# A change to a kernel

A Trainium2 kernel in raw Bass. Each change is traced through the code before it is run; then its result is given, and at the end why.

## The inputs

From the reference program:

~~~python
kernel_name = 'mk_sandwich_d1_jaxref_r8_de2e92'
_drawn_inputs = setup_inputs
def setup_inputs(seed: int=0):
    np.random.seed(seed)
    _w = jnp.asarray
    def _L0_attn_setup():
        import jax, jax.numpy as jnp
        import numpy as np
        DIM = 128
        HEADS = 16
        DIM_HEAD = 64
        SCALE = DIM_HEAD ** (-0.5)
        def _split_heads(t):
            b, n, _ = t.shape
            return t.reshape(b, n, HEADS, DIM_HEAD).transpose(0, 2, 1, 3)
        key = jax.random.key(seed)
        ks = jax.random.split(key, 7)
        init = lambda k, shape: jax.random.normal(k, shape, dtype=jnp.float32) * shape[0] ** (-0.5)
        return {'x': jax.random.normal(ks[0], (4, 512, DIM), dtype=jnp.float32), 'Wq': init(ks[1], (DIM, HEADS * DIM_HEAD)), 'Wk': init(ks[2], (DIM, HEADS * DIM_HEAD)), 'Wv': init(ks[3], (DIM, HEADS * DIM_HEAD)), 'Wg': init(ks[4], (DIM, HEADS * DIM_HEAD)), 'bg': jnp.zeros((HEADS * DIM_HEAD,), dtype=jnp.float32), 'Wo': init(ks[5], (HEADS * DIM_HEAD, DIM))}
    _L0_attn_in = _L0_attn_setup()
    def _L0_ffn_setup():
        import jax, jax.numpy as jnp
        import numpy as np
        DIM = 128
        def _reference_tuple_inner(x, W_r, W_k, W_v, mu_r, mu_k):
            B, T, C = x.shape
            x_prev = jnp.concatenate([jnp.zeros((B, 1, C), x.dtype), x[:, :-1, :]], axis=1)
            xr = mu_r * x + (1.0 - mu_r) * x_prev
            xk = mu_k * x + (1.0 - mu_k) * x_prev
            r = jax.nn.sigmoid(jnp.einsum('btc,dc->btd', xr, W_r))
            k = jnp.einsum('btc,dc->btd', xk, W_k)
            k_act = jnp.square(jax.nn.relu(k))
            out = r * jnp.einsum('btc,dc->btd', k_act, W_v)
            new_state = x[:, -1, :]
            return (out, new_state)
        key = jax.random.key(seed)
        ks = jax.random.split(key, 6)
        B, T, C = (8, 256, DIM)
        x = jax.random.normal(ks[0], (B, T, C), dtype=jnp.float32)
        s = 1.0 / np.sqrt(C)
        W_r = jax.random.uniform(ks[1], (C, C), jnp.float32, -s, s)
        W_k = jax.random.uniform(ks[2], (C, C), jnp.float32, -s, s)
        W_v = jax.random.uniform(ks[3], (C, C), jnp.float32, -s, s)
        mu_r = jax.random.uniform(ks[4], (C,), jnp.float32)
        mu_k = jax.random.uniform(ks[5], (C,), jnp.float32)
        return {'x': x, 'W_r': W_r, 'W_k': W_k, 'W_v': W_v, 'mu_r': mu_r, 'mu_k': mu_k}
    _L0_ffn_in = _L0_ffn_setup()
    _d = {'L0_attn_x': _L0_attn_in['x'], 'L0_attn_Wq': _L0_attn_in['Wq'], 'L0_attn_Wk': _L0_attn_in['Wk'], 'L0_attn_Wv': _L0_attn_in['Wv'], 'L0_attn_Wg': _L0_attn_in['Wg'], 'L0_attn_bg': _L0_attn_in['bg'], 'L0_attn_Wo': _L0_attn_in['Wo'], 'L0_ffn_W_r': _L0_ffn_in['W_r'], 'L0_ffn_W_k': _L0_ffn_in['W_k'], 'L0_ffn_W_v': _L0_ffn_in['W_v'], 'L0_ffn_mu_r': _L0_ffn_in['mu_r'], 'L0_ffn_mu_k': _L0_ffn_in['mu_k']}
    _x0 = _d['L0_attn_x']
    _d['L0_attn_x'] = jax.random.normal(jax.random.fold_in(jax.random.key(seed), 1), (8, 512, 128), dtype=_x0.dtype)
    del _x0
    return _d
def setup_inputs(seed=0):
    import zlib
    import numpy as np
    out = dict(_drawn_inputs(seed))
    spreads = {'L0_attn_bg': (0.0, 0.329)}
    factors = {}
    for name, (base, spread) in spreads.items():
        noise = np.random.default_rng([zlib.crc32(name.encode()), seed]).standard_normal(out[name].shape)
        drawn = base * np.exp(spread * noise) if base else spread * noise
        out[name] = jnp.asarray(drawn.astype(out[name].dtype))
    for name, factor in factors.items():
        out[name] = (out[name] * factor).astype(out[name].dtype)
    return out
~~~

## The kernel

This version passes the check below. Parts that the changes do not touch are left out, as marked.

~~~python
from contextlib import ExitStack
import numpy as np
import concourse.bass as bass
from concourse import mybir
F32 = mybir.dt.float32
F32R = mybir.dt.float32r
ACT = mybir.ActivationFunctionType
ALU = mybir.AluOpType
P = 128
B, T, C = 8, 512, 128
H, D = 16, 64
HD = H * D
NT = T // P
NC = HD // P
NK = NT * HD // T
HALF = 512
PAIRS = NC // 2
DW = 32
KVW = D + 2
YB = 4
RING = 4
A_LAG = 3
WO_LAG = 2
EPS = 1e-5
KV_SCALE = 0.5 * D ** -0.5
def constants():
    p = np.arange(P)
    ident = np.eye(P)
# ... lines 29 to 39 left out
def sandwich(nc, x, Wq, Wk, Wv, Wg, bg, Wo, W_r, W_k, W_v, mu_r, mu_k, consts, out):
    with ExitStack() as ctx:
        def sb(name, shape, dt=F32):
            return ctx.enter_context(nc.sbuf_tensor(name, shape, dt))
        def sem(name):
            return ctx.enter_context(nc.semaphore(name))
        bank = [ctx.enter_context(nc.psum_tensor(f"bank{i}", [P, HALF], F32)) for i in range(8)]
# ... lines 47 to 51 left out
        dbank = bank[6]
        sbank = bank[7]
        cst = sb("cst", [P, P + NC * P + NC * DW + 2 * H])
        ident = cst[:, 0:P]
# ... lines 56 to 63 left out
        wm_t = sb("wm_t", [P, 3, C])
        mu = sb("mu", [P, 2])
        x_in = sb("x_in", [P, NT, C])
        x_res = sb("x_res", [P, NT, C])
# ... lines 68 to 85 left out
        def rows(n):
            return tail[:, n, :].rearrange("p (t c) -> p t c", c=C)
        attn_t, dx, xr, xk, r_t = (tail[:, n, :] for n in range(5))
        n1, x1, x2n = (rows(n) for n in range(5, 8))
# ... lines 90 to 92 left out
        stats1, mv1, rstd1 = sb("stats1", [P, NT, 6]), sb("mv1", [P, NT, 6]), sb("rstd1", [P, NT])
        stats2, mv2, rstd2 = sb("stats2", [P, NT, 6]), sb("mv2", [P, NT, 6]), sb("rstd2", [P, NT])
        stats3, mv3, rstd3 = sb("stats3", [P, NT, 6]), sb("mv3", [P, NT, 6]), sb("rstd3", [P, NT])
        nmr2, nmr3 = sb("nmr2", [P, NT]), sb("nmr3", [P, NT])
        x2t = sb("x2t", [P, T + 1])
        k_relu, k_act, mix_t = sb("k_relu", [P, T]), sb("k_act", [P, T]), sb("mix_t", [P, T])
        n3, y_out = sb("n3", [P, NT, C]), sb("y_out", [P, NT, C])
        power = sb("power", [P, NT])
        minus1 = sb("minus1", [P, 1])
        ld_w = {n: sem(f"ld_w{n}") for n in "kqgvo"}
        ld_cst, ld_mix, ld_x, ld_res, st_out = (sem(n) for n in ("ld_cst", "ld_mix", "ld_x", "ld_res", "st_out"))
        fills, w_cent, w_hi_ready, w_lo_ready = sem("fills"), sem("w_cent"), sem("w_hi_ready"), sem("w_lo_ready")
        wk_ready = sem("wk_ready")
        sel_ready, wv_ready, wm_tr, wm_ready = sem("sel_ready"), sem("wv_ready"), sem("wm_tr"), sem("wm_ready")
        st0, var0, rs0, xn_ready = sem("st0"), sem("var0"), sem("rs0"), sem("xn_ready")
        xnhi_ready, xnlo_ready, xt_tr = sem("xnhi_ready"), sem("xnlo_ready"), sem("xt_tr")
        xthi_ready, xtlo_ready = sem("xthi_ready"), sem("xtlo_ready")
        yk_ready, yq_ready, yg_ready, zb_ready = sem("yk_ready"), sem("yq_ready"), sem("yg_ready"), sem("zb_ready")
        ek_ready, eq_ready, th_ready = sem("ek_ready"), sem("eq_ready"), sem("th_ready")
        k_ready, khi_ready, klo_ready, k_used = sem("k_ready"), sem("khi_ready"), sem("klo_ready"), sem("k_used")
        q_ready, ktx_ready, ktv_ready, kv_ready = sem("q_ready"), sem("ktx_ready"), sem("ktv_ready"), sem("kv_ready")
        ksum_ready, den_ready, den_out, den_tr = sem("ksum_ready"), sem("den_ready"), sem("den_out"), sem("den_tr")
        zt_step, zt_ready, z_tr = sem("zt_step"), sem("zt_ready"), sem("z_tr")
        z_ready, num_ready, gz_ready, o_ready = sem("z_ready"), sem("num_ready"), sem("gz_ready"), sem("o_ready")
        ohi_ready, olo_ready, o_used, at_ready = sem("ohi_ready"), sem("olo_ready"), sem("o_used"), sem("at_ready")
        attn_tr, st1, var1, rs1, n1_ready = sem("attn_tr"), sem("st1"), sem("var1"), sem("rs1"), sem("n1_ready")
        x1_ready, st2, var2, rs2, x2n_ready = sem("x1_ready"), sem("st2"), sem("var2"), sem("rs2"), sem("x2n_ready")
        x2_tr, x2t_ready, dx_ready = sem("x2_tr"), sem("x2t_ready"), sem("dx_ready")
        xr_ready, xk_ready, mr_ready, mk_ready = sem("xr_ready"), sem("xk_ready"), sem("mr_ready"), sem("mk_ready")
        rt_ready, relu_ready, kact_ready, mv_ready = sem("rt_ready"), sem("relu_ready"), sem("kact_ready"), sem("mv_ready")
        mix_ready, mix_tr, st3, var3 = sem("mix_ready"), sem("mix_tr"), sem("st3"), sem("var3")
        nmr2_ready = sem("nmr2_ready")
        rs3, nmr3_ready, n3_ready, y_ready = sem("rs3"), sem("nmr3_ready"), sem("n3_ready"), sem("y_ready")
        def need(eng, s, b, per, n):
            if isinstance(b, int) and b * per + n <= 0:
                return
            eng.wait_ge(s, b * per + n)
        x_v = x.rearrange("b (t p) c -> b p t c", p=P)
        out_v = out.rearrange("b (t p) c -> b p t c", p=P)
        block = ctx.enter_context(nc.Block())
        @block.sync
        def _(sp):
            def load_centred(n, w):
                sp.dma_start(w_f[n][0:112, :], w[0:112, :]).then_inc(ld_w[n], 16)
                sp.dma_start(w_f[n][112:127, :], w[112:127, :]).then_inc(ld_w[n], 16)
                last = w[C - 1:C, :]
                sp.dma_start(w_last[n][0:112, :], last.to_broadcast([112, HD])).then_inc(ld_w[n], 16)
                sp.dma_start(w_last[n][112:127, :], last.to_broadcast([15, HD])).then_inc(ld_w[n], 16)
            sp.dma_start(x_in[:, :, :], x_v[0]).then_inc(ld_x, 16)
            sp.wait_ge(fills, 1)
            load_centred("k", Wk)
            sp.dma_start(cst[:, :], consts).then_inc(ld_cst, 16)
            load_centred("q", Wq)
            load_centred("v", Wv)
            load_centred("g", Wg)
            sp.dma_start(w_f["g"][C - 1:C, :], bg.rearrange("(a n) -> a n", a=1)).then_inc(ld_w["g"], 16)
            sp.dma_start(wo_f.rearrange("p (j n) -> p j n", j=NC),
                         Wo.rearrange("(j p) n -> p j n", p=P)).then_inc(ld_w["o"], 16)
            for n, w in enumerate((W_r, W_k, W_v)):
                sp.dma_start(wm_raw[:, n, :], w).then_inc(ld_mix, 16)
            for n, m in enumerate((mu_r, mu_k)):
                sp.dma_start(mu[:, n:n + 1], m.rearrange("(c a) -> c a", a=1)).then_inc(ld_mix, 16)
            def body(b, one, two, ahead):
                if ahead:
                    need(sp, xn_ready, b, NT, NT)
                    sp.dma_start(x_in[:, :, :], x_v[b + 1]).then_inc(ld_x, 16)
                if one:
                    need(sp, x1_ready, b, 1, -1)
                    sp.dma_start(x_res[:, :, :], x_v[b - 1]).then_inc(ld_res, 16)
                if two:
                    need(sp, y_ready, b, 1, -1)
                    sp.dma_start(out_v[b - 2], y_out[:, :, :]).then_inc(st_out, 16)
            body(0, False, False, True)
            body(1, True, False, True)
            with sp.Fori(2, B - 1) as b:
                body(b, True, True, True)
            body(B - 1, True, True, False)
            body(B, True, True, False)
            sp.wait_ge(y_ready, B)
            sp.dma_start(out_v[B - 1], y_out[:, :, :]).then_inc(st_out, 16)
            sp.wait_ge(st_out, 16 * B)
        @block.tensor
        def _(pe):
            def split_matmul(dst, s_hi, s_lo, m_hi, m_lo, start=True, stop=True):
                pe.matmul(dst, s_hi, m_hi, start=start, stop=False)
                pe.matmul(dst, s_hi, m_lo, start=False, stop=False)
                return pe.matmul(dst, s_lo, m_hi, start=False, stop=stop)
            def transposes(src):
                for t in range(NT):
                    mm = pe.transpose(sbank[:, P * t:P * t + P], src(t), ident)
                return mm
            def transpose_x(b):
                need(pe, xn_ready, b, NT, NT)
                if isinstance(b, int) and b == 0:
                    pe.wait_ge(ld_cst, 16)
                transposes(lambda t: xn[:, t, :]).then_inc(xt_tr, 1)
            def project_k(b, i):
                t, half = i // 2, i % 2
                cols = slice(HALF * half, HALF * half + HALF)
# ... lines 192 to 215 left out
            def ktv(b, half):
                need(pe, ktx_ready, b, 2, half + 1)
                for pair in range(PAIRS * half, PAIRS * half + PAIRS):
                    for head in range(2):
                        h = 2 * pair + head
                        at = KVW * (pair % PAIRS)
                        mm = pe.matmul(abank[half][D * head:D * head + D, at:at + KVW],
                                       ktx[:, D * h:D * h + D], wv_aug[:, h, :], start=True, stop=True,
                                       tile_position=(0, D * head), skip_group_check=True)
                mm.then_inc(ktv_ready, 1)
            def project_q(b, c):
                if c < 2:
# ... lines 228 to 245 left out
            def denominators(b, half):
# ... lines 247 to 255 left out
                if half == 1:
                    mm.then_inc(den_ready, 1)
            def broadcast_z(b, c):
                if c == 0:
# ... lines 260 to 274 left out
            def project_out(b, c):
                if c == 0:
                    need(pe, z_ready, b, 1, 1)
                need(pe, ohi_ready, b, NC, c + 1)
                need(pe, olo_ready, b, NC, c + 1)
                rows = slice(P * c, P * c + P)
                split_matmul(dbank[:, :], w_hi["o"][:, rows], w_lo["o"][:, rows],
                             o_hi[:, c % RING, :], o_lo[:, c % RING, :],
                             start=c == 0, stop=c == NC - 1).then_inc(o_used, 1)
            def transpose_den(b):
                need(pe, den_out, b, 1, 1)
                for t in range(NT):
                    mm = pe.transpose(dbank[:, P * t:P * t + P], den[:, P * t:P * t + P], ident)
                mm.then_inc(den_tr, 1)
            def transpose_z(b):
                need(pe, zt_ready, b, 2, 2)
                for t in range(NT):
                    mm = pe.transpose(dbank[:, P * t:P * t + P], zt[:, t, :, :], ident)
                mm.then_inc(z_tr, 1)
            def tail_attn(b):
                need(pe, at_ready, b, 1, 1)
                need(pe, n3_ready, b, NT, 0)
                transposes(lambda t: attn_t[:, P * t:P * t + P]).then_inc(attn_tr, 1)
            def tail_x2(b, after):
                need(pe, x2n_ready, b, NT, NT)
                need(pe, xthi_ready, after, 1, 1)
                need(pe, xtlo_ready, after, 1, 1)
                transposes(lambda t: x2n[:, t, :]).then_inc(x2_tr, 1)
            def tail_r(b):
                need(pe, xr_ready, b, 1, 1)
                pe.matmul(sbank[:, :], wm_t[:, 0, :], xr, start=True, stop=True).then_inc(mr_ready, 1)
            def tail_k(b):
                need(pe, xk_ready, b, 1, 1)
                need(pe, rt_ready, b, 1, 1)
                pe.matmul(sbank[:, :], wm_t[:, 1, :], xk, start=True, stop=True).then_inc(mk_ready, 1)
            def tail_v(b):
                need(pe, kact_ready, b, 1, 1)
                pe.matmul(sbank[:, :], wm_t[:, 2, :], k_act[:, :], start=True, stop=True).then_inc(mv_ready, 1)
            def tail_mix(b):
                need(pe, mix_ready, b, 1, 1)
                transposes(lambda t: mix_t[:, P * t:P * t + P]).then_inc(mix_tr, 1)
            def outputs_and_k(b, main, one, two):
                for i in range(NK):
                    for c in ((0, 1), ())[i] if i < 2 else (i,):
                        if one:
                            broadcast_z(b - 1, c)
                            numerator(b - 1, c)
                    if main:
                        project_k(b, i)
                    if main and i >= A_LAG:
                        add_ktx(b, i - A_LAG)
                    if one and i >= WO_LAG:
                        project_out(b - 1, i - WO_LAG)
                    if two and i == 1:
                        tail_x2(b - 2, b - 1 if not main else b)
                    if two and i == 4:
                        tail_r(b - 2)
                    if two and i == 5:
                        tail_k(b - 2)
                    if two and i == 6:
                        tail_v(b - 2)
                    if two and i == 7:
                        tail_mix(b - 2)
            def q_and_gate(b, one, ahead):
# ... lines 339 to 363 left out
                for c in range(2, NC):
# ... lines 365 to 369 left out
                    if first and c == 2:
                        pe.wait_ge(ld_mix, 80)
                        for n in range(3):
                            mm = pe.transpose(sbank[:, C * n:C * n + C], wm_raw[:, n, :], ident)
                        mm.then_inc(wm_tr, 1)
                if first:
                    pe.wait_ge(wm_ready, 2)
# ... lines 377 to 379 left out
                if ahead:
                    if one:
                        need(pe, n1_ready, b, NT, 0)
                    transpose_x(b + 1)
            transpose_x(0)
            pe.wait_ge(wk_ready, 2)
            outputs_and_k(0, True, False, False)
            q_and_gate(0, False, True)
            outputs_and_k(1, True, True, False)
            q_and_gate(1, True, True)
            with pe.Fori(2, B - 1) as b:
                outputs_and_k(b, True, True, True)
                q_and_gate(b, True, True)
            outputs_and_k(B - 1, True, True, True)
            q_and_gate(B - 1, True, False)
            outputs_and_k(B, False, True, True)
            for c in range(NC - WO_LAG, NC):
                project_out(B - 1, c)
            tail_attn(B - 1)
            tail_x2(B - 1, B - 1)
            tail_r(B - 1)
            tail_k(B - 1)
            tail_v(B - 1)
            tail_mix(B - 1)
        @block.scalar
        def _(act):
            def split_x(b):
                need(act, xn_ready, b, NT, NT)
                need(act, k_used, b, NK, 0)
                act.activation(xn_hi[:, :, :], xn[:, :, :], ACT.Copy).then_inc(xnhi_ready, 1)
            def split_xt(b):
                need(act, xt_tr, b, 1, 1)
                need(act, yg_ready, b, NC, 0)
                act.activation(xt_hi[:, :], sbank[:, :], ACT.Copy).then_inc(xthi_ready, 1)
            def exp_k(b, i):
                need(act, yk_ready, b, NK, i + 1)
                if i < RING:
                    need(act, q_ready, b, NC, i + 1 - RING)
                else:
                    need(act, k_ready, b, NK, i + 1 - RING)
                act.activation(e[:, i % RING, :], kbank[i % 2][:, :], ACT.Exp,
                               bias=minus1[:, 0:1]).then_inc(ek_ready, 1)
            def round_k(b, i):
                need(act, k_ready, b, NK, i + 1)
                need(act, k_used, b, NK, i + 1 - RING)
                act.activation(k_hi[:, i % RING, :], k[:, i, :], ACT.Copy).then_inc(khi_ready, 1)
            def exp_q(b, c):
                need(act, yq_ready, b, NC, c + 1)
# ... lines 428 to 431 left out
                act.activation(e[:, c % RING, :], ybank[c % YB][:, :], ACT.Exp,
                               bias=minus1[:, 0:1]).then_inc(eq_ready, 1)
            def tanh_g(b, c):
                need(act, yg_ready, b, NC, c + 1)
                need(act, olo_ready, b, NC, c + 1 - NC)
                act.activation(th[:, c, :], ybank[c % YB][:, :], ACT.Tanh, scale=0.5).then_inc(th_ready, 1)
            def take_kv(b, half):
                need(act, ksum_ready, b, 2, half + 1)
# ... lines 440 to 442 left out
                for head in range(2):
                    d = slice(D * head, D * head + D)
                    act.activation(kv[d, pairs, d], src[d, :, 0:D], ACT.Copy, scale=KV_SCALE).then_inc(kv_ready, 1)
            def take_z(b):
                need(act, z_tr, b, 1, 1)
                need(act, zb_ready, b, NC, 0)
                act.activation(z[:, :], dbank[:, :], ACT.Copy).then_inc(z_ready, 1)
            def round_o(b, c):
                need(act, o_ready, b, NC, c + 1)
                need(act, o_used, b, NC, c + 1 - RING)
                act.activation(o_hi[:, c % RING, :], o[:, c, :], ACT.Copy).then_inc(ohi_ready, 1)
            def take_attn(b):
                need(act, o_used, b, NC, NC)
                need(act, attn_tr, b, 1, 0)
                act.activation(attn_t, dbank[:, :], ACT.Copy).then_inc(at_ready, 1)
            def take_x2(b):
                need(act, x2_tr, b, 1, 1)
                need(act, xk_ready, b, 1, 0)
                act.activation(x2t[:, 1:T + 1], sbank[:, :], ACT.Copy).then_inc(x2t_ready, 1)
            def take_r(b):
                need(act, mr_ready, b, 1, 1)
                need(act, mix_ready, b, 1, 0)
                act.activation(r_t, sbank[:, :], ACT.Tanh, scale=0.5).then_inc(rt_ready, 1)
            def take_k(b):
                need(act, mk_ready, b, 1, 1)
                act.activation(k_relu[:, :], sbank[:, :], ACT.Relu).then_inc(relu_ready, 1)
                need(act, relu_ready, b, 1, 1)
                need(act, mv_ready, b, 1, 0)
                act.activation(k_act[:, :], k_relu[:, :], ACT.Square).then_inc(kact_ready, 1)
            def norm_x1(b):
                need(act, nmr2_ready, b, 1, 1)
                need(act, x2_tr, b, 1, 0)
                for t in range(NT):
                    act.activation(x2n[:, t, :], x1[:, t, :], ACT.Identity,
                                   bias=nmr2[:, t:t + 1], scale=rstd2[:, t:t + 1]).then_inc(x2n_ready, 1)
            def norm3(b):
                need(act, nmr3_ready, b, 1, 1)
                need(act, y_ready, b, 1, 0)
                for t in range(NT):
                    act.activation(n3[:, t, :], sbank[:, P * t:P * t + P], ACT.Identity,
                                   bias=nmr3[:, t:t + 1], scale=rstd3[:, t:t + 1]).then_inc(n3_ready, 1)
            def round_w(n, src):
                act.activation(w_hi[n][:, :], src, ACT.Copy).then_inc(w_hi_ready, 1)
            def outputs_and_k(b, main, one, two):
                for i in range(NK):
                    if two and i == 2:
                        take_x2(b - 2)
                    if two and i == 5:
                        take_r(b - 2)
                    if two and i == 6:
                        take_k(b - 2)
                    if two and i == 0:
                        norm_x1(b - 2)
                    if one and i == 0:
                        round_o(b - 1, i)
                    if main and i == 0:
                        exp_k(b, 0)
                        exp_k(b, 1)
                    if main and i > 2:
                        exp_k(b, i)
                    if one and i > 0:
                        round_o(b - 1, i)
                    if main and i == 1:
                        exp_k(b, 2)
                    if main:
                        round_k(b, i)
            def q_and_gate(b, one, two, ahead):
                first = isinstance(b, int) and b == 0
                if first:
                    act.wait_ge(w_cent, 2)
                    round_w("q", w_f["q"])
                for c in range(NC):
                    exp_q(b, c)
                    if first and c == 2:
                        act.wait_ge(w_cent, 3)
                        round_w("g", w_f["g"])
                    if two and c == 3:
                        norm3(b - 2)
                    if one and c == 2:
                        take_attn(b - 1)
                for c in range(NC):
                    tanh_g(b, c)
                    if c == 1:
                        take_kv(b, 0)
                        take_kv(b, 1)
                    if first and c == 2:
                        act.wait_ge(ld_w["o"], 16)
                        round_w("o", wo_f)
                        act.wait_ge(wm_tr, 1)
                        act.activation(wm_t[:, 0:2, :], sbank[:, 0:2 * C].rearrange("p (n c) -> p n c", n=2),
                                       ACT.Copy).then_inc(wm_ready, 1)
                        act.activation(wm_t[:, 2, :], sbank[:, 2 * C:3 * C], ACT.Copy,
                                       scale=0.5).then_inc(wm_ready, 1)
                    if c == 6:
                        take_z(b)
                if ahead:
                    split_xt(b + 1)
                    split_x(b + 1)
            split_xt(0)
            split_x(0)
            outputs_and_k(0, True, False, False)
            q_and_gate(0, False, False, True)
            outputs_and_k(1, True, True, False)
            q_and_gate(1, True, False, True)
            with act.Fori(2, B - 1) as b:
                outputs_and_k(b, True, True, True)
                q_and_gate(b, True, True, True)
            outputs_and_k(B - 1, True, True, True)
            q_and_gate(B - 1, True, True, False)
            outputs_and_k(B, False, True, True)
            norm3(B - 2)
            take_attn(B - 1)
            norm_x1(B - 1)
            take_x2(B - 1)
            take_r(B - 1)
            take_k(B - 1)
            norm3(B - 1)
        @block.vector
        def _(dve):
            def moments(src, stats, mv, s_st, s_var, b):
                steps = NT + 5
                for t in range(NT):
                    dve.bn_stats(stats[:, t, :], src(t)).then_inc(s_st, 1)
                need(dve, s_st, b, steps, NT)
                dve.tensor_tensor(mv[:, :, 2], stats[:, :, 1], stats[:, :, 4], ALU.subtract).then_inc(s_st, 1)
                dve.tensor_tensor(mv[:, :, 3], stats[:, :, 1], stats[:, :, 4], ALU.add).then_inc(s_st, 1)
                dve.scalar_tensor_tensor(mv[:, :, 4], stats[:, :, 2], C * EPS, stats[:, :, 5],
                                         ALU.add, ALU.add).then_inc(s_st, 1)
                need(dve, s_st, b, steps, NT + 1)
                dve.scalar_tensor_tensor(mv[:, :, 5], mv[:, :, 2], 0.25, mv[:, :, 2],
                                         ALU.mult, ALU.mult).then_inc(s_st, 1)
                need(dve, s_st, b, steps, NT + 2)
                dve.tensor_scalar(mv[:, :, 0], mv[:, :, 3], 0.5, None, ALU.mult).then_inc(s_st, 1)
                need(dve, s_st, b, steps, NT + 4)
                dve.scalar_tensor_tensor(mv[:, :, 1], mv[:, :, 4], 1.0 / C, mv[:, :, 5],
                                         ALU.mult, ALU.add).then_inc(s_var, 1)
            def moments_x(b):
                need(dve, ld_x, b, 16, 16)
                need(dve, rs0, b, 1, 0)
                need(dve, xn_ready, b, NT, 0)
                moments(lambda t: x_in[:, t, :], stats0, mv0, st0, var0, b)
            def norm_x(b):
                need(dve, rs0, b, 1, 1)
                need(dve, xt_tr, b, 1, 0)
                need(dve, xnhi_ready, b, 1, 0)
                need(dve, xnlo_ready, b, 1, 0)
                for t in range(NT):
                    dve.tensor_scalar(xn[:, t, 0:C - 1], x_in[:, t, 0:C - 1], mv0[:, t, 0:1], rstd0[:, t:t + 1],
                                      ALU.subtract, ALU.mult).then_inc(xn_ready, 1)
            def rest_xt(b):
                need(dve, xthi_ready, b, 1, 1)
                dve.tensor_tensor(xt_lo[:, :], sbank[:, :], xt_hi[:, :].bitcast(F32), ALU.subtract).then_inc(xtlo_ready, 1)
            def elu_k(b, i):
                need(dve, ek_ready, b, NK, i + 1)
                need(dve, num_ready, b, NC, i + 1 - NC)
                dve.scalar_tensor_tensor(k[:, i, :], e[:, i % RING, :], 1.0, kbank[i % 2][:, :],
                                         ALU.min, ALU.max).then_inc(k_ready, 1)
# ... lines 600 to 604 left out
            def take_ktx(b, half):
                need(dve, k_used, b, NK, NK - 1 + half)
                need(dve, ktv_ready, b, 2, half - 1)
                dve.tensor_copy(ktx[:, HALF * half:HALF * half + HALF], abank[half][:, :]).then_inc(ktx_ready, 1)
            def take_ksum(b, half):
# ... lines 610 to 613 left out
                dve.tensor_tensor(ksum_w[:, pairs, :], src[:, :, D:D + 1].to_broadcast([P, PAIRS, DW]),
                                  denmask[:, PAIRS * half * DW:PAIRS * (half + 1) * DW]
                                  .rearrange("p (n w) -> p n w", w=DW), ALU.mult).then_inc(ksum_ready, 1)
            def take_den(b):
                need(dve, den_ready, b, 1, 1)
                need(dve, den_tr, b, 1, 0)
                dve.tensor_scalar(den[:, :], dbank[:, :], 1e-6, None, ALU.max).then_inc(den_out, 1)
            def reciprocals(b):
                need(dve, den_tr, b, 1, 1)
                src = dbank[:, :].rearrange("p (t g w) -> p t g w", t=NT, w=DW)
                dve.reciprocal(zt_f[:, :, :, :], src[:, :, :, 0:4]).then_inc(zt_step, 1)
                need(dve, zt_step, b, 2, 1)
                need(dve, z_tr, b, 1, 0)
# ... lines 627 to 629 left out
                dve.tensor_tensor(zt[:, :, :, 4:8], zt_f[:, :, :, :], zt_hi[:, :, :, :].bitcast(F32),
                                  ALU.subtract).then_inc(zt_ready, 1)
            def gate_z(b, c):
                need(dve, zb_ready, b, NC, c + 1)
                need(dve, th_ready, b, NC, c + 1)
                need(dve, o_ready, b, NC, c - 1)
                dve.scalar_tensor_tensor(gz[:, c % 2, :], th[:, c, :], 1.0, zbank[c][:, :],
                                         ALU.add, ALU.mult).then_inc(gz_ready, 1)
            def gate_numerator(b, c):
                need(dve, gz_ready, b, NC, c + 1)
                need(dve, num_ready, b, NC, c + 1)
                dve.tensor_tensor(o[:, c, :], gz[:, c % 2, :], numbank[c][:, :],
                                  ALU.mult).then_inc(o_ready, 1)
            def moments_attn(b):
                need(dve, attn_tr, b, 1, 1)
                need(dve, n1_ready, b, NT, 0)
                moments(lambda t: sbank[:, P * t:P * t + P], stats1, mv1, st1, var1, b)
            def norm_attn(b):
                need(dve, rs1, b, 1, 1)
                need(dve, x1_ready, b, 1, 0)
                for t in range(NT):
                    dve.tensor_scalar(n1[:, t, :], sbank[:, P * t:P * t + P], mv1[:, t, 0:1], rstd1[:, t:t + 1],
                                      ALU.subtract, ALU.mult).then_inc(n1_ready, 1)
            def moments_x1(b):
                need(dve, x1_ready, b, 1, 1)
                need(dve, x2n_ready, b, NT, 0)
                moments(lambda t: x1[:, t, :], stats2, mv2, st2, var2, b)
            def offsets_x1(b):
                need(dve, rs2, b, 1, 1)
                dve.scalar_tensor_tensor(nmr2[:, :], mv2[:, :, 0], -1.0, rstd2[:, :],
                                         ALU.mult, ALU.mult).then_inc(nmr2_ready, 1)
            def shift(b):
                need(dve, dx_ready, b, 1, 1)
                need(dve, mr_ready, b, 1, 0)
                dve.scalar_tensor_tensor(xr, dx, mu[:, 0:1], x2t[:, 0:T],
                                         ALU.mult, ALU.add).then_inc(xr_ready, 1)
                need(dve, mk_ready, b, 1, 0)
                dve.scalar_tensor_tensor(xk, dx, mu[:, 1:2], x2t[:, 0:T],
                                         ALU.mult, ALU.add).then_inc(xk_ready, 1)
            def mix(b):
                need(dve, mv_ready, b, 1, 1)
                need(dve, rt_ready, b, 1, 1)
                need(dve, mix_tr, b, 1, 0)
                dve.scalar_tensor_tensor(mix_t[:, :], r_t, 1.0, sbank[:, :],
                                         ALU.add, ALU.mult).then_inc(mix_ready, 1)
            def moments_mix(b):
                need(dve, mix_tr, b, 1, 1)
                need(dve, n3_ready, b, NT, 0)
                moments(lambda t: sbank[:, P * t:P * t + P], stats3, mv3, st3, var3, b)
            def offsets_mix(b):
                need(dve, rs3, b, 1, 1)
                dve.scalar_tensor_tensor(nmr3[:, :], mv3[:, :, 0], -1.0, rstd3[:, :],
                                         ALU.mult, ALU.mult).then_inc(nmr3_ready, 1)
            def centre(dst, src, last_rows, s):
                dve.tensor_tensor(dst, src, last_rows, ALU.subtract).then_inc(s, 1)
            def outputs_and_k(b, main, one, two, ahead):
                for i in range(NK):
                    if one and i == 0:
                        gate_z(b - 1, 0)
                    if two and i == 0:
                        offsets_x1(b - 2)
                    if main and i == 0:
                        rest_xt(b)
                    if one and i == 2:
                        gate_z(b - 1, 3)
                        gate_numerator(b - 1, 3)
                    if one and i > 3:
                        gate_z(b - 1, i)
                    if one and (i == 0 or i > 3):
                        gate_numerator(b - 1, i)
                    if one and i == 0:
                        gate_z(b - 1, 1)
                        gate_numerator(b - 1, 1)
                    if two and i == 7:
                        mix(b - 2)
                    if main:
                        elu_k(b, i)
                    if one and i == 0:
                        gate_z(b - 1, 2)
                        gate_numerator(b - 1, 2)
                    if two and i == 3:
                        shift(b - 2)
# ... lines 712 to 768 left out
            dve.wait_ge(ld_w["k"], 64)
            centre(w_f["k"], w_f["k"], w_last["k"], w_cent)
            dve.wait_ge(w_cent, 1)
            dve.tensor_copy(w_hi["k"][:, :], w_f["k"]).then_inc(wk_ready, 1)
            dve.wait_ge(wk_ready, 1)
            dve.tensor_tensor(w_lo["k"][:, :], w_f["k"], w_hi["k"][:, :].bitcast(F32), ALU.subtract).then_inc(wk_ready, 1)
            outputs_and_k(0, True, False, False, True)
            q_and_gate(0, False, False, True)
            outputs_and_k(1, True, True, False, True)
            q_and_gate(1, True, False, True)
            with dve.Fori(2, B - 1) as b:
                outputs_and_k(b, True, True, True, True)
                q_and_gate(b, True, True, True)
            outputs_and_k(B - 1, True, True, True, False)
            q_and_gate(B - 1, True, True, False)
            outputs_and_k(B, False, True, True, False)
            moments_mix(B - 2)
            offsets_mix(B - 2)
            moments_attn(B - 1)
            norm_attn(B - 1)
            moments_x1(B - 1)
            offsets_x1(B - 1)
            shift(B - 1)
            mix(B - 1)
            moments_mix(B - 1)
            offsets_mix(B - 1)
        @block.gpsimd
        def _(pool):
            def rsqrt(b, var_ready, mv, rstd, s, free=None):
                need(pool, var_ready, b, 1, 1)
                pool.tensor_tensor(rstd[:, :], mv[:, :, 1], power[:, :], ALU.pow).then_inc(s, 1)
            def split_x(b):
                need(pool, xnhi_ready, b, 1, 1)
                need(pool, k_used, b, NK, 0)
                pool.tensor_tensor(xn_lo[:, :, :], xn[:, :, :], xn_hi[:, :, :].bitcast(F32), ALU.subtract).then_inc(xnlo_ready, 1)
            def rest_k(b, i):
                need(pool, khi_ready, b, NK, i + 1)
                need(pool, k_used, b, NK, i + 1 - RING)
                pool.tensor_tensor(k_lo[:, i % RING, :], k[:, i, :],
                                   k_hi[:, i % RING, :].bitcast(F32), ALU.subtract).then_inc(klo_ready, 1)
            def rest_o(b, c):
                need(pool, ohi_ready, b, NC, c + 1)
                need(pool, o_used, b, NC, c + 1 - RING)
                pool.tensor_tensor(o_lo[:, c % RING, :], o[:, c, :],
                                   o_hi[:, c % RING, :].bitcast(F32), ALU.subtract).then_inc(olo_ready, 1)
            def residual1(b):
                need(pool, n1_ready, b, NT, NT)
                need(pool, ld_res, b, 16, 16)
                need(pool, y_ready, b, 1, 0)
                pool.tensor_tensor(x1[:, :, :], n1[:, :, :], x_res[:, :, :], ALU.add).then_inc(x1_ready, 1)
            def difference(b):
                need(pool, x2t_ready, b, 1, 1)
                need(pool, xk_ready, b, 1, 0)
                pool.tensor_tensor(dx, x2t[:, 1:T + 1], x2t[:, 0:T], ALU.subtract).then_inc(dx_ready, 1)
            def residual2(b):
                need(pool, n3_ready, b, NT, NT)
                need(pool, st_out, b, 16, 0)
                pool.tensor_tensor(y_out[:, :, :], n3[:, :, :], x1[:, :, :], ALU.add).then_inc(y_ready, 1)
            def rest_w(n, src, count):
                pool.wait_ge(w_hi_ready, count)
                pool.tensor_tensor(w_lo[n][:, :], src, w_hi[n][:, :].bitcast(F32), ALU.subtract).then_inc(w_lo_ready, 1)
            def outputs_and_k(b, main, one, two, ahead):
                for i in range(NK):
                    if main and i == 0:
                        split_x(b)
                    if two and i == 2:
                        difference(b - 2)
                    if one:
                        rest_o(b - 1, i)
                    if main:
                        rest_k(b, i)
            def q_and_gate(b, one, two, ahead):
                first = isinstance(b, int) and b == 0
                if ahead:
                    rsqrt(b + 1, var0, mv0, rstd0, rs0)
                if two:
                    rsqrt(b - 2, var3, mv3, rstd3, rs3)
                if first:
                    rest_w("q", w_f["q"], 1)
                if first:
                    rest_w("g", w_f["g"], 2)
                    rest_w("o", wo_f, 3)
                if two:
                    residual2(b - 2)
                if one:
                    rsqrt(b - 1, var1, mv1, rstd1, rs1)
                    residual1(b - 1)
                    rsqrt(b - 1, var2, mv2, rstd2, rs2)
            pool.wait_ge(fills, 1)
            rsqrt(0, var0, mv0, rstd0, rs0)
            outputs_and_k(0, True, False, False, True)
            q_and_gate(0, False, False, True)
            outputs_and_k(1, True, True, False, True)
            q_and_gate(1, True, False, True)
            with pool.Fori(2, B - 1) as b:
                outputs_and_k(b, True, True, True, True)
                q_and_gate(b, True, True, True)
            outputs_and_k(B - 1, True, True, True, False)
            q_and_gate(B - 1, True, True, False)
            outputs_and_k(B, False, True, True, False)
            rsqrt(B - 2, var3, mv3, rstd3, rs3)
            residual2(B - 2)
            rsqrt(B - 1, var1, mv1, rstd1, rs1)
            residual1(B - 1)
            rsqrt(B - 1, var2, mv2, rstd2, rs2)
            difference(B - 1)
            rsqrt(B - 1, var3, mv3, rstd3, rs3)
            residual2(B - 1)
_INS = ['L0_attn_x', 'L0_attn_Wq', 'L0_attn_Wk', 'L0_attn_Wv', 'L0_attn_Wg', 'L0_attn_bg', 'L0_attn_Wo',
        'L0_ffn_W_r', 'L0_ffn_W_k', 'L0_ffn_W_v', 'L0_ffn_mu_r', 'L0_ffn_mu_k']
def kernel(**inputs):
    import concourse.bacc as _bacc
    from concourse.bass_utils import run_bass_kernel_spmd as _run
    nc = _bacc.Bacc("TRN2", target_bir_lowering=False, num_devices=1)
    arrays = {f"in_{n}_dram": np.ascontiguousarray(inputs[n]) for n in _INS}
    arrays["in_consts_dram"] = constants()
    args = [nc.dram_tensor(n, a.shape, mybir.dt.from_np(a.dtype), kind="ExternalInput").ap()
            for n, a in arrays.items()]
    args.append(nc.dram_tensor("out_0_dram", (B, T, C), F32, kind="ExternalOutput").ap())
    sandwich(nc, *args)
    r = _run(nc, [arrays], core_ids=[0])
    return r.results[0]["out_0_dram"]
~~~

## The check

Each version is built for the chip and then run in the instruction-level simulator with its race detector on. The run must end, and the outputs must be finite and agree with the reference within bounds. A version can fail by a data race, a semaphore race, a deadlock, NaN or inf, wrong values, a read of memory that it has not written, or a refusal by the build. The simulator fills memory that was never written with NaN and refuses most reads of bytes that still belong to an earlier tile.

## Change 1, to the kernel above

~~~diff
--- before.py
+++ after.py
@@ -120,6 +120,9 @@
         x2_tr, x2t_ready, dx_ready = sem("x2_tr"), sem("x2t_ready"), sem("dx_ready")
         xr_ready, xk_ready, mr_ready, mk_ready = sem("xr_ready"), sem("xk_ready"), sem("mr_ready"), sem("mk_ready")
         rt_ready, relu_ready, kact_ready, mv_ready = sem("rt_ready"), sem("relu_ready"), sem("kact_ready"), sem("mv_ready")
+        last = {n: sem(f"last_{n}") for n in (
+            "attn", "attn_tr", "stats", "var", "rstd", "n1", "x1", "x2n", "x2_tr", "x2t", "dx", "xr", "xk",
+            "mr", "mk", "r", "relu", "kact", "mv", "mix", "mix_tr", "offsets", "n3", "y")}
         mix_ready, mix_tr, st3, var3 = sem("mix_ready"), sem("mix_tr"), sem("st3"), sem("var3")
         nmr2_ready = sem("nmr2_ready")
         rs3, nmr3_ready, n3_ready, y_ready = sem("rs3"), sem("nmr3_ready"), sem("n3_ready"), sem("y_ready")
@@ -127,6 +130,10 @@
             if isinstance(b, int) and b * per + n <= 0:
                 return
             eng.wait_ge(s, b * per + n)
+        def tiles(h):
+            return slice(NT // 2 * h, NT // 2 * (h + 1))
+        def tokens(h):
+            return slice(T // 2 * h, T // 2 * (h + 1))
         x_v = x.rearrange("b (t p) c -> b p t c", p=P)
         out_v = out.rearrange("b (t p) c -> b p t c", p=P)
         block = ctx.enter_context(nc.Block())
@@ -168,9 +175,10 @@
                 body(b, True, True, True)
             body(B - 1, True, True, False)
             body(B, True, True, False)
-            sp.wait_ge(y_ready, B)
-            sp.dma_start(out_v[B - 1], y_out[:, :, :]).then_inc(st_out, 16)
-            sp.wait_ge(st_out, 16 * B)
+            for h in range(2):
+                sp.wait_ge(last["y"], h + 1)
+                sp.dma_start(out_v[B - 1][:, tiles(h), :], y_out[:, tiles(h), :]).then_inc(st_out, 16)
+            sp.wait_ge(st_out, 16 * (B + 1))
         @block.tensor
         def _(pe):
             def split_matmul(dst, s_hi, s_lo, m_hi, m_lo, start=True, stop=True):
@@ -395,12 +403,31 @@
             outputs_and_k(B, False, True, True)
             for c in range(NC - WO_LAG, NC):
                 project_out(B - 1, c)
-            tail_attn(B - 1)
-            tail_x2(B - 1, B - 1)
-            tail_r(B - 1)
-            tail_k(B - 1)
-            tail_v(B - 1)
-            tail_mix(B - 1)
+            def transposes_half(dst, src, h, s):
+                for t in range(NT)[tiles(h)]:
+                    mm = pe.transpose(dst[:, P * t:P * t + P], src(t), ident)
+                mm.then_inc(s, 1)
+            def product_half(dst, n, src, h, s):
+                pe.matmul(dst[:, tokens(h)], wm_t[:, n, :], src[:, tokens(h)], start=True, stop=True).then_inc(s, 1)
+            for h in range(2):
+                pe.wait_ge(last["attn"], h + 1)
+                transposes_half(bank[0 + h], lambda t: attn_t[:, P * t:P * t + P], h, last["attn_tr"])
+            for h in range(2):
+                pe.wait_ge(last["x2n"], h + 1)
+                transposes_half(bank[2 + h], lambda t: x2n[:, t, :], h, last["x2_tr"])
+            for h in range(2):
+                pe.wait_ge(last["xk"], h + 1)
+                product_half(bank[4 + h], 1, xk, h, last["mk"])
+                if h == 1:
+                    pe.wait_ge(n3_ready, (B - 1) * NT)
+                pe.wait_ge(last["xr"], h + 1)
+                product_half(bank[6 + h], 0, xr, h, last["mr"])
+            for h in range(2):
+                pe.wait_ge(last["kact"], h + 1)
+                product_half(bank[0 + h], 2, k_act, h, last["mv"])
+            for h in range(2):
+                pe.wait_ge(last["mix"], h + 1)
+                transposes_half(bank[2 + h], lambda t: mix_t[:, P * t:P * t + P], h, last["mix_tr"])
         @block.scalar
         def _(act):
             def split_x(b):
@@ -550,31 +577,47 @@
             outputs_and_k(B - 1, True, True, True)
             q_and_gate(B - 1, True, True, False)
             outputs_and_k(B, False, True, True)
+            act.wait_ge(o_used, B * NC)
+            act.wait_ge(attn_tr, B - 1)
+            for h in range(2):
+                act.activation(attn_t[:, tokens(h)], dbank[:, tokens(h)], ACT.Copy).then_inc(last["attn"], 1)
             norm3(B - 2)
-            take_attn(B - 1)
-            norm_x1(B - 1)
-            take_x2(B - 1)
-            take_r(B - 1)
-            take_k(B - 1)
-            norm3(B - 1)
+            act.wait_ge(xk_ready, B - 1)
+            for h in range(2):
+                act.wait_ge(last["x2_tr"], h + 1)
+                act.activation(x2t[:, T // 2 * h + 1:T // 2 * (h + 1) + 1], bank[2 + h][:, tokens(h)],
+                               ACT.Copy).then_inc(last["x2t"], 1)
+            act.wait_ge(mix_ready, B - 1)
+            for h in range(2):
+                act.wait_ge(last["mk"], h + 1)
+                act.activation(k_relu[:, tokens(h)], bank[4 + h][:, tokens(h)], ACT.Relu).then_inc(last["relu"], 1)
+                act.wait_ge(last["mr"], h + 1)
+                act.activation(r_t[:, tokens(h)], bank[6 + h][:, tokens(h)], ACT.Tanh, scale=0.5).then_inc(last["r"], 1)
+            act.wait_ge(y_ready, B - 1)
+            for h in range(2):
+                act.wait_ge(last["offsets"], h + 1)
+                for t in range(NT)[tiles(h)]:
+                    act.activation(n3[:, t, :], bank[2 + h][:, P * t:P * t + P], ACT.Identity,
+                                   bias=nmr3[:, t:t + 1], scale=rstd3[:, t:t + 1]).then_inc(last["n3"], 1)
         @block.vector
         def _(dve):
-            def moments(src, stats, mv, s_st, s_var, b):
-                steps = NT + 5
-                for t in range(NT):
+            def moments(src, stats, mv, s_st, s_var, b, n=slice(0, NT)):
+                count = n.stop - n.start
+                steps = count + 5
+                for t in range(n.start, n.stop):
                     dve.bn_stats(stats[:, t, :], src(t)).then_inc(s_st, 1)
-                need(dve, s_st, b, steps, NT)
-                dve.tensor_tensor(mv[:, :, 2], stats[:, :, 1], stats[:, :, 4], ALU.subtract).then_inc(s_st, 1)
-                dve.tensor_tensor(mv[:, :, 3], stats[:, :, 1], stats[:, :, 4], ALU.add).then_inc(s_st, 1)
-                dve.scalar_tensor_tensor(mv[:, :, 4], stats[:, :, 2], C * EPS, stats[:, :, 5],
+                need(dve, s_st, b, steps, count)
+                dve.tensor_tensor(mv[:, n, 2], stats[:, n, 1], stats[:, n, 4], ALU.subtract).then_inc(s_st, 1)
+                dve.tensor_tensor(mv[:, n, 3], stats[:, n, 1], stats[:, n, 4], ALU.add).then_inc(s_st, 1)
+                dve.scalar_tensor_tensor(mv[:, n, 4], stats[:, n, 2], C * EPS, stats[:, n, 5],
                                          ALU.add, ALU.add).then_inc(s_st, 1)
-                need(dve, s_st, b, steps, NT + 1)
-                dve.scalar_tensor_tensor(mv[:, :, 5], mv[:, :, 2], 0.25, mv[:, :, 2],
+                need(dve, s_st, b, steps, count + 1)
+                dve.scalar_tensor_tensor(mv[:, n, 5], mv[:, n, 2], 0.25, mv[:, n, 2],
                                          ALU.mult, ALU.mult).then_inc(s_st, 1)
-                need(dve, s_st, b, steps, NT + 2)
-                dve.tensor_scalar(mv[:, :, 0], mv[:, :, 3], 0.5, None, ALU.mult).then_inc(s_st, 1)
-                need(dve, s_st, b, steps, NT + 4)
-                dve.scalar_tensor_tensor(mv[:, :, 1], mv[:, :, 4], 1.0 / C, mv[:, :, 5],
+                need(dve, s_st, b, steps, count + 2)
+                dve.tensor_scalar(mv[:, n, 0], mv[:, n, 3], 0.5, None, ALU.mult).then_inc(s_st, 1)
+                need(dve, s_st, b, steps, count + 4)
+                dve.scalar_tensor_tensor(mv[:, n, 1], mv[:, n, 4], 1.0 / C, mv[:, n, 5],
                                          ALU.mult, ALU.add).then_inc(s_var, 1)
             def moments_x(b):
                 need(dve, ld_x, b, 16, 16)
@@ -784,14 +827,66 @@
             outputs_and_k(B, False, True, True, False)
             moments_mix(B - 2)
             offsets_mix(B - 2)
-            moments_attn(B - 1)
-            norm_attn(B - 1)
-            moments_x1(B - 1)
-            offsets_x1(B - 1)
-            shift(B - 1)
-            mix(B - 1)
-            moments_mix(B - 1)
-            offsets_mix(B - 1)
+            for h in range(2):
+                dve.wait_ge(last["attn_tr"], h + 1)
+                moments(lambda t: bank[0 + h][:, P * t:P * t + P], stats1, mv1, last["stats"], last["var"], h, tiles(h))
+            dve.wait_ge(x1_ready, B - 1)
+            dve.wait_ge(y_ready, B - 1)
+            dve.wait_ge(ld_res, 16 * B)
+            for h in range(2):
+                dve.wait_ge(last["rstd"], 1 + h)
+                for t in range(NT)[tiles(h)]:
+                    step = dve.tensor_scalar(n1[:, t, :], bank[0 + h][:, P * t:P * t + P], mv1[:, t, 0:1],
+                                             rstd1[:, t:t + 1], ALU.subtract, ALU.mult)
+                step.then_inc(last["n1"], 1)
+                dve.wait_ge(last["n1"], h + 1)
+                dve.tensor_tensor(x1[:, tiles(h), :], n1[:, tiles(h), :], x_res[:, tiles(h), :],
+                                  ALU.add).then_inc(last["x1"], 1)
+            for h in range(2):
+                dve.wait_ge(last["x1"], h + 1)
+                moments(lambda t: x1[:, t, :], stats2, mv2, last["stats"], last["var"], 2 + h, tiles(h))
+            dve.wait_ge(x2_tr, B - 1)
+            for h in range(2):
+                dve.wait_ge(last["rstd"], 3 + h)
+                for t in range(NT)[tiles(h)]:
+                    step = dve.tensor_scalar(x2n[:, t, :], x1[:, t, :], mv2[:, t, 0:1], rstd2[:, t:t + 1],
+                                             ALU.subtract, ALU.mult)
+                step.then_inc(last["x2n"], 1)
+            dve.wait_ge(mk_ready, B - 1)
+            for h in range(2):
+                prev = x2t[:, tokens(h)]
+                dve.wait_ge(last["x2t"], h + 1)
+                dve.tensor_tensor(dx[:, tokens(h)], x2t[:, T // 2 * h + 1:T // 2 * (h + 1) + 1], prev,
+                                  ALU.subtract).then_inc(last["dx"], 1)
+                dve.wait_ge(last["dx"], h + 1)
+                dve.scalar_tensor_tensor(xk[:, tokens(h)], dx[:, tokens(h)], mu[:, 1:2], prev,
+                                         ALU.mult, ALU.add).then_inc(last["xk"], 1)
+                dve.scalar_tensor_tensor(xr[:, tokens(h)], dx[:, tokens(h)], mu[:, 0:1], prev,
+                                         ALU.mult, ALU.add).then_inc(last["xr"], 1)
+            dve.wait_ge(mv_ready, B - 1)
+            for h in range(2):
+                dve.wait_ge(last["relu"], h + 1)
+                dve.tensor_tensor(k_act[:, tokens(h)], k_relu[:, tokens(h)], bank[4 + h][:, tokens(h)],
+                                  ALU.mult).then_inc(last["kact"], 1)
+            dve.wait_ge(mix_tr, B - 1)
+            for h in range(2):
+                dve.wait_ge(last["mv"], h + 1)
+                dve.wait_ge(last["r"], h + 1)
+                dve.scalar_tensor_tensor(mix_t[:, tokens(h)], r_t[:, tokens(h)], 1.0, bank[0 + h][:, tokens(h)],
+                                         ALU.add, ALU.mult).then_inc(last["mix"], 1)
+            for h in range(2):
+                dve.wait_ge(last["mix_tr"], h + 1)
+                moments(lambda t: bank[2 + h][:, P * t:P * t + P], stats3, mv3, last["stats"], last["var"], 4 + h, tiles(h))
+            dve.wait_ge(n3_ready, (B - 1) * NT)
+            for h in range(2):
+                dve.wait_ge(last["rstd"], 5 + h)
+                dve.scalar_tensor_tensor(nmr3[:, tiles(h)], mv3[:, tiles(h), 0], -1.0, rstd3[:, tiles(h)],
+                                         ALU.mult, ALU.mult).then_inc(last["offsets"], 1)
+            dve.wait_ge(st_out, 16 * (B - 1))
+            for h in range(2):
+                dve.wait_ge(last["n3"], 2 * h + 2)
+                dve.tensor_tensor(y_out[:, tiles(h), :], n3[:, tiles(h), :], x1[:, tiles(h), :],
+                                  ALU.add).then_inc(last["y"], 1)
         @block.gpsimd
         def _(pool):
             def rsqrt(b, var_ready, mv, rstd, s, free=None):
@@ -868,12 +963,14 @@
             outputs_and_k(B, False, True, True, False)
             rsqrt(B - 2, var3, mv3, rstd3, rs3)
             residual2(B - 2)
-            rsqrt(B - 1, var1, mv1, rstd1, rs1)
-            residual1(B - 1)
-            rsqrt(B - 1, var2, mv2, rstd2, rs2)
-            difference(B - 1)
-            rsqrt(B - 1, var3, mv3, rstd3, rs3)
-            residual2(B - 1)
+            pool.wait_ge(n1_ready, (B - 1) * NT)
+            pool.wait_ge(x2n_ready, (B - 1) * NT)
+            pool.wait_ge(n3_ready, (B - 1) * NT)
+            for i, (mv, rstd) in enumerate(((mv1, rstd1), (mv2, rstd2), (mv3, rstd3))):
+                for h in range(2):
+                    pool.wait_ge(last["var"], 2 * i + h + 1)
+                    pool.tensor_tensor(rstd[:, tiles(h)], mv[:, tiles(h), 1], power[:, tiles(h)],
+                                       ALU.pow).then_inc(last["rstd"], 1)
 _INS = ['L0_attn_x', 'L0_attn_Wq', 'L0_attn_Wk', 'L0_attn_Wv', 'L0_attn_Wg', 'L0_attn_bg', 'L0_attn_Wo',
         'L0_ffn_W_r', 'L0_ffn_W_k', 'L0_ffn_W_v', 'L0_ffn_mu_r', 'L0_ffn_mu_k']
 def kernel(**inputs):
~~~

### Trace

1. The hunks, in order.
   - Names: 24 semaphores in a dict `last`; helpers `tiles(h)` (0:2, 2:4) and `tokens(h)` (0:256, 256:512).
   - SP: the final store becomes two halves gated by `last["y"]`; the final wait is `16 * (B + 1)`.
   - PE: the six tail calls for batch 7 become half-size products and transposes into banks 0 to 7 instead of `sbank` alone.
   - ACT: `attn_t` is copied in halves before `norm3(B - 2)`; then `x2t`, `k_relu`, `r_t` and `n3` by halves.
   - DVE: `moments` takes a tile slice `n`; the tail does norm, residual, shift, square, mix and final add itself.
   - Pool: the tail keeps only six half `pow` operations on `rstd1..3`.

2. Names. Does `last` collide with `last = w[C - 1:C, :]`? That assignment is inside `load_centred`, so it is local there; `last["y"]` in the SP body resolves to the dict. The printed semaphores number roughly a hundred, so 24 more stay below the 256 on the core that the Trainium skill's overview gives, of which some are reserved. No SBUF tensor is added.

3. Does `moments` count correctly with two tiles? `count` = 2, `steps` = 7. Increments on `s_st`: 2 `bn_stats`, 3 combiners, the square, the mean: 7; the last instruction increments `s_var`. For call 0 the waits are 2, 3, 4, 6: stats; column 2; column 3; columns 4 and 5 (the square is the sixth). Call 3 starts at 21 and waits 23, 24, 25, 27. Call 5 ends at 42. The default `n` gives count 4 and steps 9, as before. `var` rises 1 to 6 in the order attn 0, 1, x1 0, 1, mix 0, 1, and Pool's `2 * i + h + 1` is the same order; DVE's `rstd` waits 1+h, 3+h, 5+h match.

4. PSUM banks 0 to 5 at first reuse. Could PE write `bank[0]` while DVE still reads a `zbank` or `numbank`? PE waits `last["attn"]`, ACT waits `o_used` at 64 before it, each `project_out` needs `olo_ready`, which needs `ohi_ready`, which needs `o_ready`, which comes from `gate_numerator`. All eight gates have therefore read their banks, whatever the unseen bank assignment in `numerator` and `broadcast_z` is. Closed by `act.wait_ge(o_used, B * NC)`.

5. Bank 6 is `dbank`. `product_half(bank[6 + h], 0, ...)` with h = 0 writes it. ACT's two copies out of it increment `last["attn"]`, and PE waited for 2 in its first loop. Bank 7 is `sbank`, last read by `norm3(B - 2)`; PE waits `n3_ready` at 28 when h = 1, and DVE's `moments_mix(B - 2)` reads precede the offsets that `norm3` needs. Both are covered.

6. Later reuse. The `mv` products go to banks 0 and 1, read before by attention moments and norms on DVE; `kact` comes later on that strict FIFO queue and after waits on values derived from those norms. The mix transposes go to banks 2 and 3, read by ACT into `x2t`; `last["mix"]` follows DVE's wait for `last["x2t"]` at 2. Is there a two-reader collision? Bank 4+h is read by ACT Relu, then by DVE after `last["relu"]` h+1. Bank 2+h is read by DVE moments, then by ACT after `last["offsets"]`, which DVE issues after both moments. PE fills bank 1 while DVE reads bank 0, which are different banks.

7. Removed waits against SBUF buffers, previous batch being B-2 = 6.
   - `attn_t`: PE's old read, closed by `attn_tr` at 7.
   - `n1`: Pool's `residual1(6)` read, closed by `x1_ready` 7. `x_res`: B loads in all, closed by `ld_res` 128.
   - `x1`: Pool's `residual2(6)` read, closed by `y_ready` 7; ACT's `norm_x1(6)` read precedes `norm3(6)` on ACT, whose `n3_ready` gates that residual.
   - `x2n`: `x2_tr` 7. `xk` and `xr`: `mk_ready` 7, and `tail_r` precedes `tail_k` on PE, whose matmuls complete in order per the Trainium skill's TensorE page.
   - `x2t`: `xk_ready` 7, behind which lie `dx_ready` and Pool's read.
   - `k_act`: `mv_ready` 7. `mix_t`: `mix_tr` 7. `r_t`: `mix_ready` 7.
   - `n3`: `y_ready` 7. `nmr3`: `n3_ready` 28. `y_out`: `st_out` 112.
   - `rstd1..3`: Pool's waits on `n1_ready`, `x2n_ready`, `n3_ready` at 28; the old mv reads by Pool preceded `rs1..rs3` waits that DVE already passed.

8. Increments on only the second of two `tensor_scalar` writes (`step.then_inc`). Does that leave the first unfinished at the wait? DVE is a strict FIFO, and `moments` already relies on ordered increments there: its wait of `count + 4` needs four earlier instructions complete in sequence. Nothing reads the first tile before the second's increment: `last["n1"]` and `last["x2n"]` gate the readers.

9. The shift. h = 0 writes `x2t` columns 1:257 and reads 0:256 plus 1:257. h = 1 writes 257:513 and reads 256:512; column 256 came from the first half. DVE's reads of the first half and ACT's write of 257:513 do not meet. Column 0 is the same unchanged zero column that `shift` used earlier. `dx` is waited on before `xk` and `xr`.

10. Arithmetic and operands. relu(k) times k equals relu(k) squared. `(x1 - mean) * rstd` equals the former scale and bias. Each DVE instruction has at most one PSUM tensor, Pool touches only SBUF, and a half product of 256 fp32 fits a bank. Transposes put tiles 2 and 3 at columns 256 to 512 of the second bank, and the readers use `P * t` likewise.

11. Deadlock question: ACT now does attention copies before `norm3(6)`. The copies need PE's last `project_out`, whose inputs need no `norm3(6)`. `norm3(6)` needs DVE's offsets, issued before DVE's new loops, and Pool's `rsqrt`, issued before its new waits. DVE then waits `y_ready` 7, which Pool gives after `norm3(6)`; Pool reaches its new loop afterwards. PE waits `attn`, `x2n`, `xk`, `xr`, `kact`, `mix` in dataflow order, and ACT's order mk0, mr0, mk1, mr1 matches PE's. No cycle appears.

12. Stores. `st_out` reaches 112 before, plus 32 gives 144 = 16 * 9. The two halves share the semaphore, but the only later wait is for the total, so the partial-count warning on shared DMA semaphores does not bite. `last["n3"]` is waited at 2 and 4, matching two increments per half.

13. Forecast weighing. No fault was followed to a failure. The riskiest new access is PE writing banks 6 and 7, `dbank` and `sbank`; it is closed by `last["attn"]` at 2 and `pe.wait_ge(n3_ready, (B - 1) * NT)`. Unseen lines in the DVE section leave small doubt. The version should pass.

Verdict before the run: it passes the check (chance of passing: 88 in 100).

### Result

The version passed the check.

## Why change 1 passed

A near version failed with a data race:

~~~text
PsumBankConflict: PSUM bank conflict (core 0): DVE READ(bank0) and the earlier PE WRITE(bank0) both use PSUM bank 0, partitions 0-31, and nothing orders them: the earlier instruction is PE instruction #1488 and engine DVE is only synchronized with PE instructions through #1486.
Prior Instruction I-1347 :  PE Matmult out=[dt.float32@bank0_set+384:[[512, 128], [1, 128]]] in=[dt.float32@cst_set:[[1440, 128], [1, 128]], dt.float32@tail_set+384:[[4096, 128], [1, 128]]] start_tensor_calc=True stop_tensor_calc=True is_transpose=True tile_size=(128, 128) tile_position=(0, 0)  update:S[last_attn_tr]++1
[cut]
~~~

From that version to this one (the hunks that bear on the fault; 3 others are left out):

~~~diff
--- before.py
+++ after.py
@@ -412,19 +412,21 @@
             for h in range(2):
                 pe.wait_ge(last["attn"], h + 1)
-                transposes_half(bank[0], lambda t: attn_t[:, P * t:P * t + P], h, last["attn_tr"])
+                transposes_half(bank[0 + h], lambda t: attn_t[:, P * t:P * t + P], h, last["attn_tr"])
             for h in range(2):
                 pe.wait_ge(last["x2n"], h + 1)
-                transposes_half(bank[1], lambda t: x2n[:, t, :], h, last["x2_tr"])
+                transposes_half(bank[2 + h], lambda t: x2n[:, t, :], h, last["x2_tr"])
             for h in range(2):
                 pe.wait_ge(last["xk"], h + 1)
-                product_half(bank[5], 1, xk, h, last["mk"])
+                product_half(bank[4 + h], 1, xk, h, last["mk"])
+                if h == 1:
+                    pe.wait_ge(n3_ready, (B - 1) * NT)
                 pe.wait_ge(last["xr"], h + 1)
-                product_half(bank[4], 0, xr, h, last["mr"])
+                product_half(bank[6 + h], 0, xr, h, last["mr"])
             for h in range(2):
                 pe.wait_ge(last["kact"], h + 1)
-                product_half(bank[2], 2, k_act, h, last["mv"])
+                product_half(bank[0 + h], 2, k_act, h, last["mv"])
             for h in range(2):
                 pe.wait_ge(last["mix"], h + 1)
-                transposes_half(bank[3], lambda t: mix_t[:, P * t:P * t + P], h, last["mix_tr"])
+                transposes_half(bank[2 + h], lambda t: mix_t[:, P * t:P * t + P], h, last["mix_tr"])
         @block.scalar
         def _(act):
@@ -828,5 +830,5 @@
             for h in range(2):
                 dve.wait_ge(last["attn_tr"], h + 1)
-                moments(lambda t: bank[0][:, P * t:P * t + P], stats1, mv1, last["stats"], last["var"], h, tiles(h))
+                moments(lambda t: bank[0 + h][:, P * t:P * t + P], stats1, mv1, last["stats"], last["var"], h, tiles(h))
             dve.wait_ge(x1_ready, B - 1)
             dve.wait_ge(y_ready, B - 1)
@@ -835,5 +837,5 @@
                 dve.wait_ge(last["rstd"], 1 + h)
                 for t in range(NT)[tiles(h)]:
-                    step = dve.tensor_scalar(n1[:, t, :], bank[0][:, P * t:P * t + P], mv1[:, t, 0:1],
+                    step = dve.tensor_scalar(n1[:, t, :], bank[0 + h][:, P * t:P * t + P], mv1[:, t, 0:1],
                                              rstd1[:, t:t + 1], ALU.subtract, ALU.mult)
                 step.then_inc(last["n1"], 1)
~~~

The change splits each tail stage into two token halves, so one half is being written while the other is read. It could most easily break at the first pair: PE transposes attention tiles 2 and 3 as soon as `last["attn"]` reaches 2, while DVE, released by `last["attn_tr"]` at 1, runs `bn_stats` on tiles 0 and 1. No wait orders those two. What keeps them apart is `bank[0 + h]`: half 0 lies in bank 0, half 1 in bank 1.

The near version used `bank[0]` for both halves, at disjoint columns. Its message says a DVE read of bank 0 conflicts with PE #1488 and that DVE is synchronized only through #1486. The prior write is at column 384, tile 3, and increments `last_attn_tr`. DVE had therefore seen only the first half; the read is likely one of the first-half `bn_stats`.

The rule is from the Trainium skill's PSUM page: two engines on one bank and 32-partition quadrant collide at any address, and the chip raises an error instead of stalling. Disjoint columns do not help. The new bank indices give the later halves separate banks too, and reuse of a bank is ordered by `last["attn"]`, `last["kact"]`, `last["mix"]` and `n3_ready`.

The trace in hindsight. Step 6 decided it: "PE fills bank 1 while DVE reads bank 0, which are different banks" is the exact difference from the near version, though step 13 names banks 6 and 7 as riskiest. The recounted values hold: 42 increments on `last["stats"]`, `n3_ready` 28, `st_out` 112 then 144, `ld_res` 128. Step 9's "same unchanged zero column" rests on a fill that is not printed, and step 4 on an unseen bank assignment, which its `o_used` chain covers. The pass settles the open doubts for the simulator about races, cycles and values, including the increment on only the second `tensor_scalar` in step 8. A chip run was not run.

To carry over. When a stage is split into halves so that PE writes one while another engine reads the other, check that the halves lie in different PSUM banks or 32-partition quadrants, or that something, such as a semaphore, orders the pair; disjoint columns of one bank and quadrant still collide.
